# A change to a kernel

A Trainium2 kernel in raw Bass. Each change is traced through the code before it is run; then its result is given, and at the end why.

## The inputs

The reference program's inputs, by name, type and shape:

~~~text
L0_attn_x: float32 [4, 2048, 256]
L0_attn_Wq: float32 [256, 256]
L0_attn_Wk: float32 [256, 256]
L0_attn_Wv: float32 [256, 256]
L0_attn_Wb: float32 [16, 256]
L0_attn_Wo: float32 [256, 256]
L0_attn_conv_q: float32 [256, 4]
L0_attn_conv_k: float32 [256, 4]
L0_attn_conv_v: float32 [256, 4]
L0_attn_o_norm_w: float32 [16]
L0_ffn_gate_w: float32 [32, 256]
L0_ffn_gate_bias: float32 [32]
L0_ffn_expert_gate: float32 [32, 128, 256]
L0_ffn_expert_up: float32 [32, 128, 256]
L0_ffn_expert_down: float32 [32, 256, 128]
L0_ffn_shared_gate: float32 [256, 256]
L0_ffn_shared_up: float32 [256, 256]
L0_ffn_shared_down: float32 [256, 256]
L1_attn_A_log: float32 [16]
L1_attn_B: float32 [16, 256]
L1_attn_C: float32 [256, 16]
L1_attn_D: float32 [256]
L1_attn_W_delta: float32 [256, 256]
L1_attn_b_delta: float32 [256]
L1_ffn_weight: float32 [256, 256]
L1_ffn_bias: float32 [256]
~~~

## The kernel

This version passes the check below. Parts that the changes do not touch are left out, as marked.

~~~python
import concourse.bass as bass
from concourse import mybir
from contextlib import ExitStack
B, D, H, HD = 4, 256, 16, 16
P = 128
G = D // P
TB = 128
CH = 32
NC = TB // CH
N = B * TB
KC = 4
HIST = KC - 1
E, EG, TOPG, TOPK, SCALING = 32, 4, 2, 8, 2.5
EI = 128
SHARED = 2
NS = 16
# ... lines 17 to 22 stand in the diff
TAKEN = -3.0e38
LOG_EXP = "natural_log_exp_and_others"
TILE_BANKS = {"T": (3,), "GU": (4, 5, 6), "YT": (7,)}
LAG = 2
EARLY = 16
class Ring:
    def __init__(self, full, empty):
        self.full, self.empty = full, empty
        self.used, self.place, self.turn = [0] * len(full), {}, {}
    def take(self, name, i, banks):
        turn = self.turn.get(banks, 0)
        bank = banks[turn % len(banks)]
        self.turn[banks] = turn + 1
        self.place[name, i] = bank, self.used[bank]
        self.used[bank] += 1
        return self.place[name, i]
    def filled(self, engine, name, i):
        bank, use = self.place[name, i]
        engine.wait_ge(self.full[bank], use + 1)
        return bank
    def emptied(self, engine, name, i):
        bank, use = self.place[name, i]
        engine.wait_ge(self.empty[bank], use + 1)
class Steps:
    def __init__(self, sem):
        self.sem, self.n = sem, 0
    def did(self, instruction):
        instruction.then_inc(self.sem, 1)
        self.n += 1
    def wait(self, engine, back=0):
        engine.wait_ge(self.sem, self.n - back)
class Share:
    def __init__(self, run, per, of):
        self.run, self.per, self.of, self.at, self.done = run, per, of, 0, 0
    def __call__(self, weight):
        self.at += weight
        want = self.at * self.per // self.of
        self.run(want - self.done)
        self.done = want
def stages(j, NB):
    on = {s: j + ahead for s, ahead in (("A", 2), ("B", 1), ("C", 0), ("P", -1)) if 0 <= j + ahead < NB}
# ... lines 64 to 66 left out
def network_kernel(nc, x, wproj, wo, wdelta, wb_state, wgate, wc_state, wshared, wexp, wquant, sel,
                   ident, heads, mean, drow, brow, gbrow, convw, onorm, alog, bdelta, lower, out):
    T = x.shape[1]
    NB = T // TB
    HALVES = 2
    FIRST = NB * 11 // 16
    NR = 5
    CAP = B * FIRST * TB + TILE
# ... lines 75 to 83 stand in the diff
        def sb(name, shape, dt=F32):
            return ctx.enter_context(nc.sbuf_tensor(name, shape, dt))
        def sb1(name, shape, dt=F32):
            return first.enter_context(nc.sbuf_tensor(name, shape, dt))
        def sem(name):
            return ctx.enter_context(nc.semaphore(name))
        identity = sb("identity", [P, P])
        w_quant = sb("w_quant", [P, G, D])
        one_col = sb("one_col", [P, 1])
        zero_col = sb("zero_col", [P, 1])
        eps_col = sb("eps_col", [P, 1])
        eps5_col = sb("eps5_col", [P, 1])
        least_col = sb("least_col", [P, 1])
# ... lines 97 to 107 stand in the diff
        tile_no = sb("tile_no", [P, NQ])
        tab = sb("tab", [P, HALVES, P], I32)
        ztab = sb("ztab", [P, HALVES, E], I32)
        cnt = sb("cnt", [P, E])
        cnt_i = sb("cnt_i", [P, E], I32)
        ntile = sb("ntile", [P, E])
        t_incl = sb("t_incl", [P, E])
# ... lines 115 to 121 stand in the diff
        qs = sb("qs", [P, NC * D // QB, 3])
        w_proj = sb1("w_proj", [P, G, 4, D])
# ... lines 124 to 157 left out
        before = sb1("before", [P, P])
        x_res = sb1("x_res", [P, NC, D])
# ... lines 160 to 175 left out
        left = sb1("left", [P, NC, E])
        wsum = sb1("wsum", [P, NC])
# ... lines 178 to 203 stand in the diff
        xT3 = sb("xT3", [P, G, N])
        sq3 = sb("sq3", [P, 2 * G, N])
        d_all = sb("d_all", [P, TB])
        d_a = sb("d_a", [P, TB])
        d_bx = sb("d_bx", [P, TB])
# ... lines 209 to 217 left out
        ps = ctx.enter_context(nc.psum_tensor("ps", [P, 8, 512], F32))
# ... lines 219 to 224 left out
        s_xe = [sem(f"s_xe{n}") for n in range(8)]
        ring = Ring(s_xf, s_xe)
        PHASES = ("pre", "route", "tail", "quant")
        s_var, s_ln, s_std, s_off, s_xn = ({ph: sem(f"{name}_{ph}") for ph in PHASES}
# ... lines 229 to 231 left out
        s_later = sem("s_later")
# ... lines 233 to 263 left out
        s_oln = sem("s_oln")
        s_orn = sem("s_orn")
# ... lines 266 to 272 stand in the diff
        s_tabf = sem("s_tabf")
        s_tab = sem("s_tab")
        s_ztab = sem("s_ztab")
        s_zero = sem("s_zero")
        s_ends = [sem(f"s_ends{h}") for h in range(HALVES)]
        s_xt = [sem(f"s_xt{n}") for n in range(NX)]
# ... lines 279 to 293 stand in the diff
                     (w_shared[:], wshared), (bias_row[:, 0:D], brow[0:1, :]),
                     (bias_row[:, D:2 * D], brow[0:1, :]),
                     (ones_mean[:], mean), (b_delta[:], bdelta))
        later = ((qa0.rearrange("p (o d) -> p o d", d=D), wquant), (w_delta[:], wdelta), (w_bs[:], wb_state), (d_diag[:].rearrange("p k d -> p (k d)"), drow))
        later += tuple((w_cs[32 * b:32 * b + 32, :], wc_state[32 * b:32 * b + 32, b * D:(b + 1) * D])
# ... lines 299 to 301 left out
        CHUNKS = NC * NB
        SENT = 16 * NC * TOPK
# ... lines 304 to 310 left out
        def _(pe):
# ... lines 312 to 314 left out
            def into(name, i):
                bank, use = ring.take(name, i, TILE_BANKS.get(name, banks))
                if use:
                    pe.wait_ge(s_xe[bank], use)
                return bank
            def done(last, bank):
                last.then_inc(s_xf[bank], 1)
            banks = (0, 1, 2)
            def turn_rows(name, i, src, *gs):
                for g in gs or range(G):
                    bank = into(f"{name}{g}", i)
                    for c in range(NC):
                        last = pe.transpose(ps[:, bank, c * P:(c + 1) * P], src[:, c, g * P:(g + 1) * P],
                                            identity[:])
                    done(last, bank)
            def pairs(i, c):
# ... lines 331 to 333 left out
                for b in range(B):
                    for e in range(2):
                        for g in range(G):
                            at = slice(b * TB + c * CH, b * TB + (c + 1) * CH)
# ... lines 338 to 410 left out
            def attention(p, *ms):
                pe.wait_ge(s_oT, p + 1)
                for m in ms:
# ... lines 414 to 416 left out
                            last = pe.matmul(ps[:, bank, (c % 2) * D:(c % 2 + 1) * D], oT[:, k, c * P:(c + 1) * P],
                                             w_o[:, k, :], start=k == 0, stop=k == G - 1)
# ... lines 419 to 425 stand in the diff
                ring.emptied(pe, "RT1", p)
                for c in range(NC):
# ... lines 428 to 431 left out
            def shared_up(p, name, part, n):
# ... lines 433 to 435 left out
                for k in range(G):
                    at = part * G * EI + k * EI
# ... lines 438 to 457 left out
            def tables(h):
                bank = into("CN", h)
                done(pe.matmul(ps[:, bank, 0:E], ones_all[:], macc[:, NC, :], start=True, stop=True), bank)
                if h:
                    slots(2)
# ... lines 463 to 468 stand in the diff
                A, Bs, C, Ps = a is not None, b_ is not None, "C" in on, p is not None
                if C:
# ... lines 471 to 554 left out
            def turn_tile(t):
                pe.wait_ge(s_xt[t % NX], 16 * (t // NX + 1))
# ... lines 557 to 562 left out
            def up_tile(t):
# ... lines 564 to 566 left out
                for half in range(2):
                    for k in range(G):
                        at = half * G * EI + k * EI
# ... lines 570 to 579 left out
            def slots(n):
                for _ in range(n):
                    t = next(tiles, None)
                    if t is None:
                        return
                    if t < NT:
                        up_tile(t)
                    if t >= LAG:
                        down_tile(t - LAG)
                    if t + 2 < NT:
                        turn_tile(t + 2)
# ... lines 591 to 595 left out
            tiles = iter(range(NT + LAG))
# ... lines 597 to 666 left out
            def skips(i):
                for m in range(2):
                    bank = into(f"Y{m}", i)
                    for c in (2 * m, 2 * m + 1):
                        for k in range(G):
                            at = (c % 2) * D + k * P
# ... lines 673 to 692 left out
            pe.wait_ge(s_later, ALL_LATER)
# ... lines 694 to 702 left out
            share = Share(slots, SL, 22)
# ... lines 704 to 731 left out
        def _(sp):
            for dst, src in constants:
                sp.dma_start(dst, src).then_inc(s_const, 16)
            def load_x(i):
                if i:
                    sp.wait_ge(s_xn["pre"], i)
                for src, dst in by_quadrant(x[:, i * TB:(i + 1) * TB, :], x_in):
                    sp.dma_start(dst, src).then_inc(s_x, 16)
            def load_res(i):
                if i:
                    sp.wait_ge(s_x1, i)
                    sp.dma_start(x1s[i - 1], x_res[:].rearrange("p c d -> p (c d)")).then_inc(s_x1st, 16)
                    sp.wait_ge(s_x1st, 16 * i)
                if i < NB:
                    for src, dst in by_quadrant(x[:, i * TB:(i + 1) * TB, :], x_res):
                        sp.dma_start(dst, src).then_inc(s_xres, 16)
# ... lines 748 to 750 left out
            sp.wait_ge(s_init, 1)
            for h in range(HALVES):
                for n in range(E):
                    sp.dma_start(xs[h][E * CAP + n * TILE:E * CAP + (n + 1) * TILE, :]
                                 .rearrange("(p r) d -> p (r d)", r=2), zeros[:]).then_inc(s_zero, 16)
            def clear_end(h, e):
                sp.wait_ge(s_ztab, h + 1)
                at = sp.value_load(ztab[0:1, h, e:e + 1], min_val=0, max_val=ROWS - TILE)
                sp.dma_start(xs[h][bass.ds(at, TILE), :].rearrange("(p r) d -> p (r d)", r=2), zeros[:])\
                    .then_inc(s_ends[h], 16)
# ... lines 761 to 769 left out
            sp.wait_ge(s_tab, 1)
            sp.wait_ge(s_ku, CHUNKS)
            sp.wait_ge(s_pu, CHUNKS)
            sp.wait_ge(s_oev, CHUNKS)
            sp.wait_ge(s_sev, CHUNKS + 1)
            sp.wait_ge(s_zero, 16 * HALVES * E)
            sp.wait_ge(s_ends[0], 16 * E)
            sp.wait_ge(s_scat, SENT * FIRST)
            def load_tile(t):
                h, n = (0, t) if t < NTH[0] else (1, t - NTH[0])
# ... lines 780 to 785 stand in the diff
                q = 4 + n // P
                e = sp.value_load(tab[q:q + 1, h, n % P:n % P + 1], min_val=0, max_val=E - 1)
                if t >= NW:
# ... lines 789 to 838 stand in the diff
            def root(ph, i):
                nc.scalar.preload_act_table_set(LOG_EXP)
# ... lines 841 to 843 left out
                nc.scalar.activation(std[ph][:], std[ph][:], ACT.Exp, scale=-0.5).then_inc(s_std[ph], 1)
            def rows(ph, i, dst, src):
                act.wait_ge(s_off[ph], i + 1)
                for c in range(NC):
                    last = nc.scalar.activation(dst[:, c, :], src[:, c, :], ACT.Identity, bias=off[ph][:, c:c + 1],
                                                scale=std[ph][:, c:c + 1])
                last.then_inc(s_xn[ph], 1)
            def input_rows(i):
                act.wait_ge(s_prod, i)
                rows("pre", i, xn, x_in)
# ... lines 854 to 860 stand in the diff
                rows("tail", i, xa, x3[:, i % NX3])
            def empty(name, i, dst, func=ACT.Copy, **more):
                bank = ring.filled(act, name, i)
                src = ps[:, bank, :]
                if len(dst.shape) == 3:
                    src = src.rearrange("p (c d) -> p c d", c=dst.shape[1])
                nc.scalar.activation(dst, src, func, **more).then_inc(s_xe[bank], 1)
# ... lines 868 to 876 left out
            def new_rows(j, c):
# ... lines 878 to 881 left out
                nc.scalar.activation(o[:, j % 2, :, c].rearrange("p g b m -> p g (b m)"),
                                     ps[:, QP, 0:D].rearrange("p (g n) -> p g n", g=G), ACT.Copy).then_inc(s_oev, 1)
            def new_values(j, c):
# ... lines 885 to 889 left out
                nc.scalar.activation(u_sb[:], ps[:, RU, D:2 * D], ACT.Copy).then_inc(s_uev, 1)
            def history(i):
                nc.scalar.activation(raw[:, :, :, 0:HIST], raw[:, :, :, TB:TB + HIST], ACT.Copy).then_inc(s_hist, 1)
                act.wait_ge(s_hist, i + 1)
            def raws(i, *ns):
                for n in ns:
# ... lines 896 to 901 left out
                    nc.scalar.activation(raw[:, n, :, HIST:].rearrange("p b (c t) -> p b c t", c=NC), by_chunk,
                                         ACT.Copy).then_inc(s_xe[bank], 1)
            def betas(i, *gs):
                act.wait_ge(s_prod, i)
                for g in gs:
                    bank = ring.filled(act, f"PROJ{3 * G + g}", i)
                    nc.scalar.activation(beta[:, g, :].rearrange("p (b c t) -> p b c t", b=B, c=NC),
                                         ps[:, bank, :].rearrange("p (c b t) -> p b c t", c=NC, b=B), ACT.Sigmoid)\
                        .then_inc(s_xe[bank], 1)
# ... lines 911 to 917 left out
            def raised(i, *ns):
                for n in ns:
                    bank = ring.filled(act, f"NORM{n}", i)
                    nc.scalar.activation(sq[:, n, :], ps[:, bank, :], ACT.Relu, bias=less_col[:])\
                        .then_inc(s_xe[bank], 1)
            def norms(i):
# ... lines 924 to 929 left out
                for n in range(2):
                    act.wait_ge(s_nln, 2 * i + n + 1)
                    nc.scalar.activation(sq[:, G * n:G * n + G, :], sq[:, G * n:G * n + G, :], ACT.Exp,
                                         scale=-0.5).then_inc(s_norm, 1)
# ... lines 934 to 940 stand in the diff
                act.wait_ge(s_ored, p + 1)
                nc.scalar.activation(o_rs[:], o_rs[:], ACT.Ln, bias=eps_col[:], scale=1.0 / HD).then_inc(s_oln, 1)
                act.wait_ge(s_oln, p + 1)
                nc.scalar.activation(o_rs[:], o_rs[:], ACT.Exp, scale=-0.5).then_inc(s_orn, 1)
# ... lines 945 to 947 left out
            def sigmoids(p):
                bank = ring.filled(act, "LG", p)
                nc.scalar.activation(scores[:], ps[:, bank, 0:NC * E].rearrange("p (c e) -> p c e", c=NC),
                                     ACT.Sigmoid).then_inc(s_xe[bank], 1)
# ... lines 952 to 1029 left out
            def tile_in(t):
                if t >= NH:
                    ring.filled(act, "GU", t - NH)
                empty("T", t, xT2[:, t % NH].rearrange("p g n -> p (g n)"))
            def tile_gate(t):
                bank = ring.filled(act, "GU", t)
                if t >= NH:
# ... lines 1037 to 1050 stand in the diff
                    if t is None:
# ... lines 1052 to 1065 stand in the diff
            tiles = iter(range(NT + LAG))
            tile_in(0)
# ... lines 1068 to 1072 left out
            halves("RT", p, xT1, 1)
            halves("RT", p, xT1, 0)
            slots(1)
            gate(p, 0)
# ... lines 1077 to 1086 stand in the diff
                for dst, src in by_quadrant(out[:, i * TB:(i + 1) * TB, :], x3[:, i % NX3]):
                    act.dma_start(dst, src).then_inc(s_store, 16)
            def delta_turns(i):
                if i:
                    ring.filled(act, "Y1", i - 1)
                for g in range(G):
                    empty(f"XT3{g}", i, xT3[:, g, :])
            def softplus(i):
                if i:
                    ring.filled(act, "MB", i - 1)
                for g in range(G):
# ... lines 1098 to 1100 left out
                    nc.scalar.activation(sq3[:, 2 + g, :], ps[:, bank, :], ACT.Relu, bias=b_delta[:, g:g + 1])\
                        .then_inc(s_xe[bank], 1)
                nc.scalar.preload_act_table_set(LOG_EXP)
                for g in range(G):
                    act.wait_ge(s_spi, 4 * i + g + 1)
                    nc.scalar.activation(sq3[:, g, :], sq3[:, g, :], ACT.Exp, scale=-1.0).then_inc(s_spi, 1)
# ... lines 1107 to 1109 left out
            def decays(i):
# ... lines 1111 to 1114 left out
                nc.scalar.activation(d_all[:], ps[:, bank, 0:TB], ACT.Copy).then_inc(s_da, 1)
                nc.scalar.activation(d_a[:], ps[:, bank, 0:TB], ACT.Exp, scale=a_neg[:]).then_inc(s_da, 1)
            def quant_turns(i):
                if i:
                    ring.filled(act, "QO1", i - 1)
                for g in range(G):
                    empty(f"QT{g}", i, quantT[:, g, :])
# ... lines 1122 to 1129 stand in the diff
            tail_rows(0)
            slots(1)
# ... lines 1132 to 1137 left out
            share = Share(slots, SL, 22)
            for i in range(NB):
                if i:
                    quant_turns(i - 1)
                share(6)
                root("quant", i)
                if i + 1 < NB:
                    root("tail", i + 1)
# ... lines 1146 to 1153 stand in the diff
                    share(2)
                    softplus(i + 1)
                    share(3)
# ... lines 1157 to 1163 left out
            store(NB - 1)
        @block.vector
# ... lines 1166 to 1171 stand in the diff
                st.wait(dve)
                for c in range(NC):
# ... lines 1174 to 1230 left out
            V.memset(zeros[:], 0.0).then_inc(s_init, 1)
# ... lines 1232 to 1245 left out
            sI.wait(dve)
# ... lines 1247 to 1253 left out
            sI.wait(dve)
# ... lines 1255 to 1259 left out
            sI.wait(dve)
            sI.did(V.tensor_tensor(m_strict[:], m_incl[:], eye[:], ALU.subtract))
            sI.did(V.tensor_scalar(tile_no[:, 0:1], tile_no[:, 0:1], -1.0, float(P), ALU.mult, ALU.add))
            sI.did(V.tensor_scalar(ecap1[:], ecap1[:], 1.0 - CAP, None, ALU.add))
# ... lines 1264 to 1269 stand in the diff
                dve.wait_ge(s_x, 64 * (i + 1))
                norm_stats(x_in, "pre", sA)
            def pre_rows(i):
                offsets("pre", i)
            def tap(i, n, k):
# ... lines 1275 to 1278 left out
                dst = conv[:, n, :].rearrange("p (b t) -> p b t", b=B)
                last = V.scalar_tensor_tensor(dst, raw[:, n, :, k:k + TB], conv_w[:, n // G, n % G, k:k + 1], dst,
                                              ALU.mult, ALU.add)
                if k < HIST - 1:
                    sA.did(last)
                    at = sA.n
                    tapped[n] = lambda: dve.wait_ge(s_dA, at)
# ... lines 1286 to 1340 left out
            def solve(j0, j1):
                for j in range(j0, j1):
                    rows = CH - 1 - j
# ... lines 1344 to 1363 left out
            def new_state(j, c):
# ... lines 1365 to 1367 left out
                V.tensor_tensor(s_sb[:].rearrange("p g b m -> p (g b) m"),
                                ps[:, ST, 0:D].rearrange("p (n m) -> p n m", m=2 * HD),
                                s_mask[:].unsqueeze(1).broadcast_to([P, G * B, 2 * HD]), ALU.mult).then_inc(s_sev, 1)
# ... lines 1371 to 1374 left out
            def head_norm(p):
                dve.wait_ge(s_orn, p + 1)
                flat = o[:, p % 2].rearrange("p g c b m -> p (g c b m)")
                rows = flat.rearrange("p (n d) -> p n d", d=HD)
# ... lines 1379 to 1384 left out
            def residual(p):
                row = x_res[:].rearrange("p (m two) d -> p m (two d)", two=2)
                dve.wait_ge(s_xres, 64 * (p + 1))
                for m in range(2):
                    bank = ring.filled(dve, f"WO{m}", p)
                    V.tensor_tensor(row[:, m], row[:, m], ps[:, bank, :], ALU.add).then_inc(s_xe[bank], 1)
# ... lines 1391 to 1395 left out
            def choose(p):
# ... lines 1397 to 1438 left out
                for c in range(NC):
                    last = V.tensor_tensor(macc[:, c + 1, :], macc[:, c, :], took[:, c, :], ALU.add)
# ... lines 1441 to 1454 left out
            def positions(p):
                st = sP
                bank = ring.filled(dve, "RK", p)
                V.tensor_tensor(posv[:], ps[:, bank, 0:NC * E].rearrange("p (c e) -> p c e", c=NC),
                                ecap1[:].unsqueeze(1).broadcast_to([P, NC, E]), ALU.add).then_inc(s_xe[bank], 1)
# ... lines 1460 to 1477 stand in the diff
                V.tensor_tensor(h_s[:, n, :], silu_s, ps[:, bank, :], ALU.mult).then_inc(s_xe[bank], 1)
            def shared_rows(p):
                dve.wait_ge(s_xn["route"], p + 1)
                row = x_res[:].rearrange("p (m two) d -> p m (two d)", two=2)
                for m in range(2):
                    bank = ring.filled(dve, f"SD{m}", p)
                    V.tensor_tensor(row[:, m], row[:, m], ps[:, bank, :], ALU.add).then_inc(s_xe[bank], 1)
# ... lines 1485 to 1487 left out
            def tables(h):
                st = sP
                bank = ring.filled(dve, "CN", h)
                V.tensor_copy(cnt[:], ps[:, bank, 0:E]).then_inc(s_xe[bank], 1)
                st.did(V.memset(macc[:, NC, :], 0.0))
                ring.emptied(dve, "CN", h)
                V.scalar_tensor_tensor(ztab[:, h], cnt[:], -1.0, ecap1[:], ALU.add, ALU.add).then_inc(s_ztab, 1)
                st.did(V.tensor_scalar(cnt_i[:], cnt[:], float(TILE - 1), None, ALU.add))
                st.wait(dve)
# ... lines 1497 to 1506 stand in the diff
                st.did(V.tensor_tensor(cmp_t[:], upto, tile_no[:].unsqueeze(2).broadcast_to([P, NQ, E]), ALU.is_le))
                st.wait(dve)
                st.did(V.tensor_reduce(tab_f[:, 1, 0:NQ], cmp_t[:], AX.X, ALU.add))
# ... lines 1510 to 1515 left out
                st.did(V.tensor_scalar(tab_f[:, 0, 0:NQ], tab_f[:, 0, 0:NQ], float(TILE), None, ALU.mult))
                st.wait(dve)
                st.did(V.scalar_tensor_tensor(tab_f[:, 0, 0:NQ], tab_f[:, 1, 0:NQ], float(CAP), tab_f[:, 0, 0:NQ],
# ... lines 1519 to 1528 stand in the diff
                A, Bs, C, Ps = a is not None, b_ is not None, "C" in on, p is not None
                if C:
# ... lines 1531 to 1604 left out
                    new_inputs(a)
                if Ps:
# ... lines 1607 to 1626 stand in the diff
                if t >= NH:
                    ring.filled(dve, "YT", t - NH)
                V.tensor_tensor(h2[:, t % NH, :], sg2[:, t % NH, :], ps[:, bank, TILE:2 * TILE], ALU.mult)\
                    .then_inc(s_xe[bank], 1)
            def slots(n):
                for _ in range(n):
                    t = next(tiles, None)
                    if t is None:
# ... lines 1635 to 1642 stand in the diff
            residual(p)
            route_rows(p)
# ... lines 1645 to 1657 left out
            for p in range(NB):
                if p == NB - 1:
                    dve.wait_ge(s_later, ALL_LATER)
# ... lines 1661 to 1690 stand in the diff
            def tail_rows(i):
                offsets("tail", i)
            def scan(i):
                dve.wait_ge(s_da, 2 * (i + 1))
                bank = ring.filled(dve, "MB", i)
                V.tensor_tensor(d_bx[:], d_all[:], ps[:, bank, TB:2 * TB], ALU.mult).then_inc(s_xe[bank], 1)
# ... lines 1697 to 1702 left out
            def add(name, i):
                row = x3[:, i % NX3].rearrange("p (m two) d -> p m (two d)", two=2)
                for m in range(2):
                    bank = ring.filled(dve, f"{name}{m}", i)
                    V.tensor_tensor(row[:, m], row[:, m], ps[:, bank, :], ALU.add).then_inc(s_xe[bank], 1)
# ... lines 1708 to 1720 left out
            share = Share(slots, SL, 22)
# ... lines 1722 to 1758 left out
def kernel(**inputs):
# ... lines 1760 to 1775 left out
    def rows(v):
        return np.ascontiguousarray(np.broadcast_to(v, (P,) + v.shape))
# ... lines 1778 to 1814 left out
~~~

## The check

Each version is built for the chip and then run in the instruction-level simulator with its race detector on. The run must end, and the outputs must be finite and agree with the reference within bounds. A version can fail by a data race, a semaphore race, a deadlock, NaN or inf, wrong values, a read of memory that it has not written, or a refusal by the build. The simulator fills memory that was never written with NaN and refuses most reads of bytes that still belong to an earlier tile. The race detector takes semaphore waits and drains, with what follows from them, as order. Queue order serves between TensorE's matmuls and transposes, except in the row-tile case below; on another engine it does not order a compute instruction's write after an earlier compute instruction's read, whatever the distance. It also counts as data races, when nothing orders them, two engines on one PSUM bank and 32-partition quadrant, reads included; two matmuls from different row tiles of one tiling mode into one bank and quadrant; and two Pool instructions in which different Q7 cores both read or both write the same 16 partitions, the cores being counted from each operand's start partition. A wait on an engine's compute instruction covers its earlier compute instructions. Most reads of SBUF or PSUM bytes last written under another tensor's name are refused, padding included.

## Change 1, to the kernel above

~~~diff
--- before.py
+++ after.py
@@ -17,6 +17,7 @@
 QB = 32
 TILE = 256
 EW = 2 * G * EI + D
+ROW = D + 3 * TOPK
 F32, I32 = mybir.dt.float32, mybir.dt.int32
 ALU, ACT, AX = mybir.AluOpType, mybir.ActivationFunctionType, mybir.AxisListType
 STEP_MAGIC = 1.5 * 2.0 ** 20
@@ -75,9 +76,12 @@
     NTH = [B * TB * blocks * TOPK // TILE + E - 1 for blocks in (FIRST, NB - FIRST)]
     NT = sum(NTH)
     NQ = -(-max(NTH) // P)
+    NY = 4
+    SPARE = NY * TILE
     ROWS = E * CAP + E * TILE
-    xs = [nc.dram_tensor(f"scr_xs{h}", [ROWS, D], F32, kind="Internal").ap() for h in range(HALVES)]
-    ys = [nc.dram_tensor(f"scr_ys{h}", [NTH[h] * TILE, D], F32, kind="Internal").ap() for h in range(HALVES)]
+    xs = [nc.dram_tensor(f"scr_xs{h}", [ROWS, ROW], F32, kind="Internal").ap() for h in range(HALVES)]
+    ys = [nc.dram_tensor(f"scr_ys{h}", [SPARE + blocks * B * TB * TOPK, D], F32, kind="Internal").ap()
+          for h, blocks in enumerate((FIRST, NB - FIRST))]
     x1s = nc.dram_tensor("scr_x1", [NB, P, NC * D], F32, kind="Internal").ap()
     with ExitStack() as ctx:
         first = ctx.enter_context(ExitStack())
@@ -97,11 +101,13 @@
         less_col = sb("less_col", [P, 1])
         a_neg = sb("a_neg", [P, 1])
         a_log = sb("a_log", [P, 1])
-        wsel = sb("wsel", [P, NB, NC, TOPK])
         idx = sb("idx", [P, NR, NC, TOPK], I32)
-        idx_y = sb("idx_y", [P, NB, NC, TOPK], I32)
-        pos8 = sb("pos8", [P, NB, NC, TOPK])
-        steps_y = sb("steps_y", [P, HALVES, E])
+        row_ids = sb("row_ids", [P, NC, TOPK])
+        id_base = sb("id_base", [P, 1])
+        spare = sb("spare", [P, NY, 2])
+        in_tile = sb("in_tile", [P, 2])
+        place = sb("place", [P, NT, 2])
+        diag = sb("diag", [P, NQ, P])
         ones_all = sb("ones_all", [P, P])
         macc = sb("macc", [P, NC + 1, E])
         ecap1 = sb("ecap1", [P, E])
@@ -115,7 +121,7 @@
         cmp_t = sb("cmp_t", [P, NQ, E])
         mul_t = sb("mul_t", [P, NQ, E])
         tab_f = sb("tab_f", [P, 2, 4])
-        zeros = sb("zeros", [P, 2 * D])
+        zeros = sb("zeros", [P, 2 * ROW])
         bias_row = sb("bias_row", [1, 2 * D])
         ones_mean = sb("ones_mean", [P, 2 * NS])
         b_delta = sb("b_delta", [P, G])
@@ -178,26 +184,28 @@
         gw = sb1("gw", [P, NC, E])
         took = sb1("took", [P, NC, E])
         posv = sb1("posv", [P, NC, E])
-        xn_r = sb1("xn_r", [P, NR, NC, D])
+        xn_r = sb1("xn_r", [P, NR, NC, ROW])
         silu_s = sq_o[:, 0:N]
         oh1 = tu[:, 1].rearrange("p i k -> p (i k)").rearrange("p (c k e) -> p c k e", c=NC, k=TOPK)
         first.close()
-        NX, NW, NY, NX3, NH = 6, 6, 4, 4, 3
+        NX, NW, NX3, NH, NRT = 6, 6, 4, 3, 16
         SL = (NTH[1] + LAG - 30) // (FIRST - 2)
-        xt = sb("xt", [P, NX, 2, D])
+        xt = sb("xt", [P, NX, 2, ROW])
         wr = sb("wr", [P, NW, EW])
         xT2 = sb("xT2", [P, NH, G, TILE])
         sg2 = sb("sg2", [P, NH, TILE])
         h2 = sb("h2", [P, NH, TILE])
         y2 = sb("y2", [P, NY, 2, D])
-        oh2 = sb("oh2", [P, NC, TOPK, E])
-        sum2 = sb("sum2", [P, NC, TOPK])
+        hit = sb("hit", [P, 2, TOPK])
+        hit_of = sb("hit_of", [P, 2, 2, TOPK])
+        of_row = sb("of_row", [P, NRT, 2, 2])
+        idx_t = sb("idx_t", [P, NRT, 2], I32)
         w_delta = sb("w_delta", [P, G, D])
         w_bs = sb("w_bs", [P, G, 2 * NS])
         w_cs = sb("w_cs", [P, D])
         d_diag = sb("d_diag", [P, G, P])
         NG = 6
-        yg = sb("yg", [P, NG, TOPK, D])
+        yg = sb("yg", [P, NG, TOPK + 1, D])
         x3 = sb("x3", [P, NX3, NC, D])
         xa = sb("xa", [P, NC, D])
         xq = sb("xq", [P, NC, D])
@@ -266,7 +274,8 @@
         s_on = sem("s_on")
         s_took = sem("s_took")
         s_idx = sem("s_idx")
-        s_idx_y = sem("s_idx_y")
+        s_diag = sem("s_diag")
+        s_route = sem("s_route")
         s_x1 = sem("s_x1")
         s_scat = sem("s_scat")
         s_dA, s_dB, s_dP, s_dT = (sem(f"s_d{n}") for n in "ABPT")
@@ -279,15 +288,14 @@
         s_wr = [sem(f"s_wr{n}") for n in range(NW)]
         s_2s = sem("s_2s")
         s_ys = [sem(f"s_ys{n}") for n in range(NY)]
-        s_x3 = [sem(f"s_x3{n}") for n in range(NX3)]
-        s_yg = [sem(f"s_yg{n}") for n in range(4)]
+        s_yg = [sem(f"s_yg{n}") for n in range(NG)]
         s_comb = sem("s_comb")
         s_spi = sem("s_spi")
         s_sp = sem("s_sp")
         s_da = sem("s_da")
         s_hs = sem("s_hs")
         s_store = sem("s_store")
-        s_d3, s_dq = sem("s_d3"), sem("s_dq")
+        s_d3, s_dq, s_dR = sem("s_d3"), sem("s_dq"), sem("s_dR")
         constants = ((identity[:], ident), (a_log[:], alog),
                      (o_norm[:], onorm), (w_proj[:], wproj), (conv_w[:], convw), (ones_head[:], heads),
                      (w_o[:], wo), (w_gate[:], wgate), (gbias_row[:], gbrow), (lower_tri[:], lower),
@@ -419,7 +427,7 @@
                     done(last, bank)
             def route_turn(p, g):
                 pe.wait_ge(s_xn["route"], p + 1)
-                turn_rows("RT", p, xn_r[:, p % NR], g)
+                turn_rows("RT", p, xn_r[:, p % NR, :, 0:D], g)
             def logits(p):
                 bank = into("LG", p)
                 ring.emptied(pe, "RT0", p)
@@ -463,6 +471,10 @@
                 pe.wait_ge(s_tabf, h + 1)
                 bank = into("TB", h)
                 done(pe.transpose(ps[0:8, bank, 0:P], tab_f[:].rearrange("p w q -> p (w q)"), identity[:]), bank)
+                pe.wait_ge(s_diag, h + 1)
+                bank = into("BC", h)
+                done(pe.matmul(ps[:, bank, 0:NQ * P], ones_all[:], diag[:].rearrange("p q n -> p (q n)"),
+                               start=True, stop=True), bank)
             for j in range(-2, NB):
                 on = stages(j, NB)
                 a, b_, p = on.get("A"), on.get("B"), on.get("P")
@@ -780,6 +792,7 @@
                 at = sp.value_load(tab[n // P:n // P + 1, h, n % P:n % P + 1], min_val=0, max_val=ROWS - TILE)
                 if t >= NX:
                     ring.filled(sp, "T", t - NX)
+                    sp.wait_ge(s_route, t - NX + 1)
                 sp.dma_start(xt[:, t % NX].rearrange("p r d -> p (r d)"),
                              xs[h][bass.ds(at, TILE), :].rearrange("(p r) d -> p (r d)", r=2))\
                     .then_inc(s_xt[t % NX], 16)
@@ -789,50 +802,94 @@
                     ring.filled(sp, "YT", t - NW)
                 sp.dma_start(wr[:, t % NW, :], wexp[bass.ds(e, 1), :, :].rearrange("o p w -> p (o w)"))\
                     .then_inc(s_wr[t % NW], 16)
-            for t in range(NT):
-                if t == NTH[0]:
-                    sp.wait_ge(s_ends[1], 16 * E)
-                    sp.wait_ge(s_scat, SENT * NB)
-                load_tile(t)
-                if t == EARLY + 8:
-                    load_res(NB)
-                    for dst, src in later:
-                        sp.dma_start(dst, src).then_inc(s_later, 16)
-                if t % 4 == 3 and 0 <= t // 4 - EARLY // 2 < E:
-                    clear_end(1, t // 4 - EARLY // 2)
+            def slots(n):
+                for _ in range(n):
+                    t = next(tiles, None)
+                    if t is None:
+                        return
+                    if t == NTH[0]:
+                        sp.wait_ge(s_ends[1], 16 * E)
+                        sp.wait_ge(s_scat, SENT * NB)
+                    load_tile(t)
+                    if t == EARLY + 8:
+                        load_res(NB)
+                        for dst, src in later:
+                            sp.dma_start(dst, src).then_inc(s_later, 16)
+                    if t % 4 == 3 and 0 <= t // 4 - EARLY // 2 < E:
+                        clear_end(1, t // 4 - EARLY // 2)
+            def load_rows(n):
+                if n >= CHUNKS:
+                    return
+                i, c = n // NC, n % NC
+                h = int(i >= FIRST)
+                if n == NC * FIRST:
+                    slots(NT)
+                if n in (0, NC * FIRST):
+                    for m in range(NY):
+                        sp.wait_ge(s_ys[m], 32 * (-(-(sum(NTH[:h + 1]) - m) // NY)))
+                if n >= NG:
+                    sp.wait_ge(s_comb, n - NG + 1)
+                at = SPARE + (n - h * NC * FIRST) * P * TOPK
+                sp.dma_start(yg[:, n % NG, 0:TOPK, :].rearrange("p k d -> p (k d)"),
+                             ys[h][at:at + P * TOPK, :].rearrange("(p k) d -> p (k d)", k=TOPK))\
+                    .then_inc(s_yg[n % NG], 16)
+                sp.dma_start(yg[:, n % NG, TOPK, :], x1s[i][:, c * D:(c + 1) * D]).then_inc(s_yg[n % NG], 16)
+            def combined(i, c, run):
+                load_rows(NC * i + c + NG)
+                run(2)
+            tiles = iter(range(NT))
+            slots(NTH[0] + 9 + NX)
+            for n in range(NG):
+                load_rows(n)
+            share = Share(slots, SL, 22)
+            for c in range(NC):
+                combined(0, c, slots)
+                slots(1)
+            slots(2)
+            combined(1, 0, slots)
+            combined(1, 1, slots)
+            slots(3)
+            for i in range(NB):
+                share(1)
+                if i + 1 < NB:
+                    combined(i + 1, 2, share)
+                    combined(i + 1, 3, share)
+                share(11)
+                if i + 2 < NB:
+                    share(1)
+                    combined(i + 2, 0, share)
+                    combined(i + 2, 1, share)
+                share(1)
             sp.wait_ge(s_store, 64 * NB)
         @block.gpsimd
         def _(pool):
-            for i in range(NB):
-                pool.wait_ge(s_idx, i + 1)
+            def send_rows(i, c, k):
+                if c == 0 and k == 0:
+                    pool.wait_ge(s_idx, i + 1)
+                sent = (NC * i + c) * TOPK + k
+                if sent:
+                    pool.wait_ge(s_scat, 16 * sent)
+                nc.gpsimd.indirect_dma_start(
+                    xs[int(i >= FIRST)][:, :], bass.IndirectOffsetOnAxis(idx[:, i % NR, c, k:k + 1], 0),
+                    xn_r[:, i % NR, c, :], None).then_inc(s_scat, 16)
+            def store_tile(t):
+                pool.wait_ge(s_route, t + 1)
+                ring.emptied(pool, "YT", t)
+                if t >= 2:
+                    pool.wait_ge(s_ys[(t - 2) % NY], 32 * ((t - 2) // NY + 1))
+                for r in range(2):
+                    nc.gpsimd.indirect_dma_start(
+                        ys[int(t >= NTH[0])][:, :], bass.IndirectOffsetOnAxis(idx_t[:, t % NRT, r:r + 1], 0),
+                        y2[:, t % NY, r, :], None).then_inc(s_ys[t % NY], 16)
+            BESIDE = 3
+            for i in range(NB - BESIDE):
                 for c in range(NC):
                     for k in range(TOPK):
-                        sent = (NC * i + c) * TOPK + k
-                        if sent:
-                            pool.wait_ge(s_scat, 16 * sent)
-                        nc.gpsimd.indirect_dma_start(
-                            xs[int(i >= FIRST)][:, :], bass.IndirectOffsetOnAxis(idx[:, i % NR, c, k:k + 1], 0),
-                            xn_r[:, i % NR, c, :], None).then_inc(s_scat, 16)
-            pool.wait_ge(s_idx_y, NB)
-            fetched = 0
-            for i in range(NB):
-                h = int(i >= FIRST)
-                if i in (0, FIRST):
-                    for n in range(NY):
-                        pool.wait_ge(s_ys[n], 16 * (-(-(sum(NTH[:h + 1]) - n) // NY)))
-                for c in range(NC):
-                    n = NC * i + c
-                    if n >= NG:
-                        pool.wait_ge(s_comb, n - NG + 1)
-                    for k in range(TOPK):
-                        landed = fetched - 2
-                        if landed >= 0:
-                            pool.wait_ge(s_yg[landed % 4], 16 * (landed // 4 + 1))
-                        nc.gpsimd.indirect_dma_start(
-                            yg[:, n % NG, k, :], None,
-                            ys[h][:, :], bass.IndirectOffsetOnAxis(idx_y[:, i, c, k:k + 1], 0))\
-                            .then_inc(s_yg[fetched % 4], 16)
-                        fetched += 1
+                        send_rows(i, c, k)
+            for t in range(NT):
+                store_tile(t)
+                if t < BESIDE * NC * TOPK:
+                    send_rows(NB - BESIDE + t // (NC * TOPK), t // TOPK % NC, t % TOPK)
         @block.scalar
         def _(act):
             CONV_ORDER = (2, 3, 0, 1, 4, 5)
@@ -854,7 +911,7 @@
             def route_rows(p):
                 if p >= NR:
                     act.wait_ge(s_scat, SENT * (p - NR + 1))
-                rows("route", p, xn_r[:, p % NR], x_res)
+                rows("route", p, xn_r[:, p % NR, :, 0:D], x_res)
             def tail_rows(i):
                 if i:
                     ring.filled(act, "XT31", i - 1)
@@ -934,7 +991,7 @@
             def squares(p):
                 act.wait_ge(s_oev, NC * (p + 1))
                 if p:
-                    act.wait_ge(s_idx, p)
+                    ring.emptied(act, "SU1", p - 1)
                 nc.scalar.activation(sq_o[:], o[:, p % 2].rearrange("p g c b m -> p (g c b m)"), ACT.Square).then_inc(s_osq, 1)
             def inverses(p):
                 nc.scalar.preload_act_table_set(LOG_EXP)
@@ -1037,14 +1094,14 @@
                     ring.emptied(act, "GU", t - NH)
                 nc.scalar.activation(sg2[:, t % NH, :], ps[:, bank, 0:TILE], ACT.Silu).then_inc(s_2s, 1)
             def tile_out(t):
+                act.wait_ge(s_route, t + 1)
                 if t >= NY:
-                    act.wait_ge(s_ys[t % NY], 16 * (t // NY))
-                empty("YT", t, y2[:, t % NY].rearrange("p r d -> p (r d)"))
-            def store_tile(t):
-                h, n = (0, t) if t < NTH[0] else (1, t - NTH[0])
-                ring.emptied(act, "YT", t)
-                act.dma_start(ys[h][n * TILE:(n + 1) * TILE, :].rearrange("(p r) d -> p (r d)", r=2),
-                              y2[:, t % NY].rearrange("p r d -> p (r d)")).then_inc(s_ys[t % NY], 16)
+                    act.wait_ge(s_ys[t % NY], 32 * (t // NY))
+                bank = ring.filled(act, "YT", t)
+                for r in range(2):
+                    last = nc.scalar.activation(y2[:, t % NY, r, :], ps[:, bank, r * D:(r + 1) * D], ACT.Copy,
+                                                scale=of_row[:, t % NRT, r, 1:2])
+                last.then_inc(s_xe[bank], 1)
             def slots(n):
                 for _ in range(n):
                     t = next(tiles, None)
@@ -1052,14 +1109,10 @@
                         return
                     if t < NT:
                         tile_gate(t)
-                    if t > LAG:
-                        store_tile(t - LAG - 1)
                     if t >= LAG:
                         tile_out(t - LAG)
                     if t + 2 < NT:
                         tile_in(t + 2)
-                    if t == NT + LAG - 1:
-                        store_tile(t - LAG)
             p = NB - 1
             squares(p)
             inverses(p)
@@ -1077,10 +1130,6 @@
             gate(p, 1)
             sigmoids(p)
             slots(NTH[0] - 6)
-            def load_x3(i):
-                if i >= NX3:
-                    act.wait_ge(s_store, 64 * (i - NX3 + 1))
-                act.dma_start(x3[:, i % NX3].rearrange("p c d -> p (c d)"), x1s[i]).then_inc(s_x3[i % NX3], 16)
             def store(i):
                 ring.emptied(act, "QO0", i)
                 ring.emptied(act, "QO1", i)
@@ -1122,8 +1171,6 @@
             for g in range(G):
                 bank = ring.filled(act, f"WQ{g}", 0)
                 nc.scalar.activation(w_quant[:, g, :], ps[:, bank, 0:D], ACT.Copy).then_inc(s_xe[bank], 1)
-            load_x3(0)
-            load_x3(1)
             slots(21)
             root("tail", 0)
             slots(1)
@@ -1146,8 +1193,6 @@
                 share(2)
                 if i + 1 < NB:
                     tail_rows(i + 1)
-                if i + 2 < NB:
-                    load_x3(i + 2)
                 share(2)
                 if i + 1 < NB:
                     delta_turns(i + 1)
@@ -1166,6 +1211,7 @@
         def _(dve):
             V = nc.vector
             sA, sB, sP, sT, s3, sQ, sI = (Steps(s) for s in (s_dA, s_dB, s_dP, s_dT, s_d3, s_dq, s_init))
+            sR = Steps(s_dR)
             def norm_stats(src, ph, st):
                 for c in range(NC):
                     st.did(V.bn_stats(stats[ph][:, c, :], src[:, c, :]))
@@ -1264,6 +1310,21 @@
             sI.wait(dve)
             for n in range(1, NQ):
                 sI.did(V.tensor_scalar(tile_no[:, n:n + 1], tile_no[:, 0:1], float(n * P), None, ALU.add))
+            sI.did(V.tensor_scalar(id_base[:], tile_no[:, 0:1], float(TOPK), float(SPARE - 1), ALU.mult, ALU.add))
+            for c in range(NC):
+                sI.did(V.tensor_tensor_scan(row_ids[:, c, :], ones_all[:, 0:TOPK], ones_all[:, 0:TOPK], zero_col[:],
+                                            ALU.mult, ALU.add))
+            for r in range(2):
+                for n in range(NY):
+                    sI.did(V.tensor_scalar(spare[:, n, r:r + 1], tile_no[:, 0:1], 2.0, float(n * TILE + r),
+                                           ALU.mult, ALU.add))
+                sI.did(V.tensor_scalar(in_tile[:, r:r + 1], tile_no[:, 0:1], 2.0, float(r + 1), ALU.mult, ALU.add))
+            sI.wait(dve)
+            for c in range(NC):
+                sI.did(V.tensor_scalar(row_ids[:, c, :], row_ids[:, c, :], float(c * P * TOPK), None, ALU.add))
+            sI.wait(dve)
+            flat_ids = row_ids[:].rearrange("p c k -> p (c k)")
+            sI.did(V.tensor_tensor(flat_ids, flat_ids, id_base[:].broadcast_to([P, NC * TOPK]), ALU.add))
             sI.wait(dve)
             dve.sem_inc(s_ready, 1)
             def pre_means(i):
@@ -1460,18 +1521,24 @@
                 ring.emptied(dve, "RK", p)
                 st.did(V.tensor_tensor(posv[:], posv[:], took[:], ALU.mult))
                 st.wait(dve)
+                if p >= NR:
+                    dve.wait_ge(s_scat, SENT * (p - NR + 1))
                 for c in range(NC):
-                    st.did(V.max(pos8[:, p, c, :], posv[:, c, :]))
-                st.wait(dve)
-                V.tensor_scalar(idx[:, p % NR], pos8[:, p], -1.0, None, ALU.add).then_inc(s_idx, 1)
+                    st.did(V.max(xn_r[:, p % NR, c, D:D + TOPK], posv[:, c, :]))
             def weights(p):
                 st = sP
+                pos8, ids, w8 = (xn_r[:, p % NR, :, D + n * TOPK:D + (n + 1) * TOPK] for n in range(3))
+                first_id = float((p - (FIRST if p >= FIRST else 0)) * NC * P * TOPK)
+                st.wait(dve)
+                st.did(V.tensor_scalar(ids, row_ids[:], first_id, None, ALU.add))
                 st.did(V.tensor_tensor(oh1, posv[:].unsqueeze(2).broadcast_to([P, NC, TOPK, E]),
-                                       pos8[:, p].unsqueeze(3).broadcast_to([P, NC, TOPK, E]), ALU.is_equal))
+                                       pos8.unsqueeze(3).broadcast_to([P, NC, TOPK, E]), ALU.is_equal))
                 st.wait(dve)
                 st.did(V.tensor_tensor(oh1, oh1, gw[:].unsqueeze(2).broadcast_to([P, NC, TOPK, E]), ALU.mult))
                 st.wait(dve)
-                st.did(V.tensor_reduce(wsel[:, p], oh1, AX.X, ALU.add))
+                st.did(V.tensor_reduce(w8, oh1, AX.X, ALU.add))
+                st.wait(dve)
+                V.tensor_scalar(idx[:, p % NR], pos8, -1.0, None, ALU.add).then_inc(s_idx, 1)
             def gated(p, n):
                 ring.emptied(dve, f"SG{n}", p)
                 bank = ring.filled(dve, f"SU{n}", p)
@@ -1497,10 +1564,7 @@
                 st.did(V.tensor_scalar(cnt_i[:], cnt_i[:], 8, None, ALU.logical_shift_right))
                 st.wait(dve)
                 st.did(V.tensor_copy(ntile[:], cnt_i[:]))
-                st.did(V.memset(steps_y[:, h, 0:1], 0.0))
-                st.wait(dve, 1)
-                st.did(V.tensor_scalar(steps_y[:, h, 1:], ntile[:, 0:E - 1], float(TILE), -float(CAP),
-                                       ALU.mult, ALU.add))
+                st.wait(dve)
                 st.did(V.tensor_tensor_scan(t_incl[:], ones_all[:, 0:E], ntile[:], zero_col[:], ALU.mult, ALU.add))
                 st.wait(dve)
                 upto = t_incl[:].unsqueeze(1).broadcast_to([P, NQ, E])
@@ -1519,10 +1583,20 @@
                                               ALU.mult, ALU.add))
                 st.wait(dve)
                 V.tensor_scalar(tab_f[:, 1, 0:NQ], tab_f[:, 1, 0:NQ], float(E - 1), None, ALU.min).then_inc(s_tabf, 1)
+                V.tensor_tensor(diag[:], identity[:].unsqueeze(1).broadcast_to([P, NQ, P]),
+                                tab_f[:, 0, 0:NQ].unsqueeze(2).broadcast_to([P, NQ, P]), ALU.mult).then_inc(s_diag, 1)
                 bank = ring.filled(dve, "TB", h)
                 V.tensor_copy(tab[0:8, h], ps[0:8, bank, 0:P]).then_inc(s_xe[bank], 1)
                 ring.emptied(dve, "TB", h)
                 dve.sem_inc(s_tab, 1)
+                bank = ring.filled(dve, "BC", h)
+                t0 = sum(NTH[:h])
+                st.did(V.tensor_scalar(place[:, t0:t0 + NTH[h], 0], ps[:, bank, 0:NTH[h]], in_tile[:, 0:1], None,
+                                       ALU.add))
+                V.tensor_scalar(place[:, t0:t0 + NTH[h], 1], ps[:, bank, 0:NTH[h]], in_tile[:, 1:2], None,
+                                ALU.add).then_inc(s_xe[bank], 1)
+                st.wait(dve)
+                ring.emptied(dve, "BC", h)
             for j in range(-2, NB):
                 on = stages(j, NB)
                 a, b_, p = on.get("A"), on.get("B"), on.get("P")
@@ -1607,20 +1681,21 @@
                     shared_rows(p)
                 if "H" in on:
                     tables(on["H"])
-            def rows_of_y(p):
-                h = int(p >= FIRST)
-                st = s3
-                shape = [P, NC, TOPK, E]
-                st.did(V.tensor_tensor(oh2[:], pos8[:, p].unsqueeze(3).broadcast_to(shape),
-                                       ecap1[:].unsqueeze(1).unsqueeze(1).broadcast_to(shape), ALU.is_ge))
-                st.wait(dve)
-                st.did(V.tensor_tensor(oh2[:], oh2[:], steps_y[:, h].unsqueeze(1).unsqueeze(1).broadcast_to(shape),
-                                       ALU.mult))
-                st.wait(dve)
-                st.did(V.tensor_reduce(sum2[:], oh2[:], AX.X, ALU.add))
-                st.wait(dve)
-                V.scalar_tensor_tensor(idx_y[:, p], sum2[:], -1.0, pos8[:, p], ALU.add, ALU.add)\
-                    .then_inc(s_idx_y, 1)
+            def route_tile(t):
+                st = sR
+                dve.wait_ge(s_xt[t % NX], 16 * (t // NX + 1))
+                if t >= NRT:
+                    dve.wait_ge(s_ys[t % NY], 32 * ((t - NRT) // NY + 1))
+                said = xt[:, t % NX, :, D:ROW].rearrange("p r (w k) -> p r w k", w=3)
+                st.did(V.tensor_tensor(hit[:], said[:, :, 0, :], place[:, t].unsqueeze(2).broadcast_to([P, 2, TOPK]),
+                                       ALU.is_equal))
+                st.wait(dve)
+                st.did(V.tensor_tensor(hit_of[:], said[:, :, 1:3, :], hit[:].unsqueeze(2)
+                                       .broadcast_to([P, 2, 2, TOPK]), ALU.mult))
+                st.wait(dve)
+                st.did(V.tensor_reduce(of_row[:, t % NRT], hit_of[:], AX.X, ALU.add))
+                st.wait(dve)
+                V.tensor_tensor(idx_t[:, t % NRT], of_row[:, t % NRT, :, 0], spare[:, t % NY], ALU.max).then_inc(s_route, 1)
             def tile_step(t):
                 dve.wait_ge(s_2s, t + 1)
                 bank = ring.place["GU", t][0]
@@ -1635,8 +1710,12 @@
                         return
                     if t < NT:
                         tile_step(t)
+                    if t + 2 < NT:
+                        route_tile(t + 2)
             p = NB - 1
             tiles = iter(range(NT + LAG))
+            route_tile(0)
+            route_tile(1)
             head_sums(p)
             head_norm(p)
             slots(2)
@@ -1661,30 +1740,18 @@
                     V.tensor_tensor(d_diag[:], d_diag[:], identity[:].unsqueeze(1).broadcast_to([P, G, P]), ALU.mult)\
                         .then_inc(s_skip, 1)
                     quantize(qa0, qb0, qc0, G * D // QB, sQ, slots).then_inc(s_wqr, 1)
-                rows_of_y(p)
                 slots((NTH[0] - EARLY) // NB)
             slots((NTH[0] - EARLY) % NB - 6)
-            def combine(i, c, k0=0, k1=TOPK):
+            def combine(i, c):
                 n = NC * i + c
-                for way in range(4):
-                    dve.wait_ge(s_yg[way], 16 * TOPK // 4 * (n + 1))
-                if c == 0 and k0 == 0:
-                    dve.wait_ge(s_x3[i % NX3], 16 * (i // NX3 + 1))
-                row = x3[:, i % NX3, c, :]
-                for k in range(k0, k1):
-                    if k:
-                        s3.wait(dve)
-                    last = V.scalar_tensor_tensor(row, yg[:, n % NG, k, :], wsel[:, i, c, k:k + 1], row,
-                                                  ALU.mult, ALU.add)
-                    if k < TOPK - 1:
-                        s3.did(last)
-                if k1 == TOPK:
-                    last.then_inc(s_comb, 1)
+                dve.wait_ge(s_yg[n % NG], 32 * (n // NG + 1))
+                if c == 0 and i >= NX3:
+                    dve.wait_ge(s_store, 64 * (i - NX3 + 1))
+                V.tensor_reduce(x3[:, i % NX3, c, :], yg[:, n % NG].rearrange("p k d -> p d k"), AX.X, ALU.add)\
+                    .then_inc(s_comb, 1)
             def combine_between(i, c, run=slots):
-                combine(i, c, 0, TOPK // 2)
-                run(1)
-                combine(i, c, TOPK // 2)
-                run(1)
+                combine(i, c)
+                run(2)
             def tail_means(i):
                 dve.wait_ge(s_comb, NC * (i + 1))
                 norm_stats(x3[:, i % NX3], "tail", s3)
~~~

### Trace

1. Hunks in order.
- Constants: `ROW = D + 3*TOPK` = 280.
- DRAM: `xs` rows are ROW wide. `ys` becomes SPARE (1024) spare rows plus one row per (token, k).
- Persistent SBUF: `wsel`, `idx_y`, `pos8`, `steps_y` go. `row_ids`, `id_base`, `spare`, `in_tile`, `place`, `diag` come. `zeros` is 560 wide.
- Phase SBUF: `xn_r` and `xt` rows are 280. `hit`, `hit_of`, `of_row`, `idx_t` are new, `oh2` and `sum2` go, `yg` has 9 rows per slot.
- Semaphores: `s_diag`, `s_route`, `s_dR`, six `s_yg`; `s_x3` and `s_idx_y` go.
- PE: `xn_r` sliced to 0:D; a new "BC" bank and matmul.
- SP: `s_route` wait, tile loads in `slots`, new `load_rows`.
- Pool: `send_rows`, `store_tile`.
- ACT: `squares` wait, scaled `tile_out`, no tile store or x3 load.
- DVE: id constants, routing fields, `place`, `route_tile`, one-reduce `combine`.

2. Id constants. `cmp_t` compares `upto` with `tile_no`, so column 0 holds p. `id_base` = 8p + 1023. The scan of ones from `zero_col` gives 1..8, `c*1024` is added, then `id_base`: 1024 + 8p + k + 1024c with k from 0. `sI.wait(dve)` stands between each write and its reader. `spare[n,r]` = 256n + 2p + r is below 1024. `in_tile[r]` = 2p + r + 1.

3. Routing fields. `V.max` writes columns 256..263, ids go to 264..271 and weights to 272..279. `weights` opens with `st.wait(dve)`, and another wait precedes the `idx` write that increments `s_idx`. Is the scatter's 280-wide read fully written and ordered? Columns 0:256 come from ACT before PE's turns, logits and ranking; the rest precedes `s_idx`. Reuse at p=5 waits `s_scat >= SENT*1` in `positions` and in `route_rows`. PE reads only 0:D, disjoint from DVE's columns. Closed.

4. Operand rank: `pos8` is now a strided [4][8] with a zero-step E, three free dimensions. `gw...broadcast_to([P, NC, TOPK, E])` already needs three. `hit_of`'s operands also have three, in SBUF. Legal.

5. Tables. Does `diag` read finished data? `tab_f[:,0]` is followed by `st.wait(dve)`. ones.T @ diag gives column q*128+n = tab[n,q], the start of tile q*128+n. With NB=16 as a trial, FIRST=11, NTH=(207,111), NQ=2, so 256 columns fit one bank; `tab_f` has four columns, so NQ cannot pass 4 and 512 still fits. PE waits `s_diag` before reading. At h=1, `diag` and `tab_f` are rewritten after DVE took "BC",0 as filled. `place` is finished by `st.wait` and `ring.emptied(dve, "BC", h)`. One extra turn keeps the rule that an item waits for the item three back, so the shift of banks adds no cycle by itself.

6. Does a hit find the right slot? `posv` is e*CAP+1+rank and the row lies at `pos8 - 1`; `place` is start + 2p + r + 1, equal exactly for the row's own k. A zeroed row has pos 0 and `place` is at least 1, so no hit: id 0, weight 0. `ALU.max` then picks the spare row. A tile spans 256 rows and `clear_end` zeroes 256 from cnt, so no unwritten row is loaded. `zeros` is 2*280, matching "(p r) d".

7. `route_tile` hazards. `hit` is rewritten for t+1 after the multiply was waited for; `hit_of` after the reduce was waited for. `of_row` and `idx_t` slots return at t=16, with `s_ys[0] >= 32`: tile 0's two stores have landed, and Pool had waited for "YT",0 emptied, so ACT's scale read is done. t=17 waits on `s_ys[1]`. `xt` reload waits `s_route, t - NX + 1`, which covers the tag read.

8. Stores. Tile 4 uses `s_ys[0]`; Pool at tile 2 waited `s_ys[0] >= 32`, so no early completion of tile 4 can fill tile 0's count. ACT at t=4 waits 32 before rewriting `y2[0]`. Tiles t and t-1 in flight write different ids or different spare blocks. Could the detector count any two indirect writes as overlapping? The old `clear_end(1)` and Pool's scatters to `xs[1]` were also on different engines, with no printed wait between them, so actual rows are what matter. Indices within one DMA are unique, as the Trainium skill's DMA page demands of scatters.

9. Pool order. For t<96 the sends are blocks 13, 14, 15. Does any producer need them sooner? The largest printed wait is SENT*(15-5+1), eleven blocks, and thirteen are sent first. SP's `SENT * NB` comes at t=207, after store 95. Block 15 at t=64 waits `s_idx` 16, produced in DVE's last phase-one block among the early tiles. No cycle.

10. Early `route_tile(0)` stands before `head_sums(p)`. SP needs `s_sev`, `s_oev`, `s_ku` for all chunks and `s_scat` for 11 blocks; the C stage ends inside the j loop, so DVE's wait does not block SP.

11. SP's combined schedule. 222 loads come first, then rows 0..5 after `s_ys[m] >= 32*ceil((207-m)/4)`, the exact store counts. Row 6 waits `s_comb` 1. SP stays six tiles ahead where DVE needs two. At n=44 SP, from combine (9,2), loads all remaining tiles. DVE then has rows 39..43 loaded. By SP's own counts DVE's slots stand at 237 before the loop, plus 81 over nine rounds = 318; the last two run in round 9 before combine (11,0), where the share reached is 17*9//22 = 6. Weights sum 1+2+2+11+1+2+2+1 = 22. DVE's own schedule lines are left out, but nothing printed makes a cycle.

12. Combine. A row load adds 32 to `s_yg[n%6]`; the wait is `32*(n//NG+1)`, and the next load waits for `s_comb`. Row 8 of the slot is `x1s`, stored and waited for at t=24. The reduce over 9 gives residual plus the weighted sum. `x3` reuse waits `s_store, 64*(i-3)`, replacing the removed `load_x3` wait.

13. `squares` now waits for "SU1" emptied, the last printed read of `silu_s`, the alias of `sq_o`. Another scratch use of `sq_o` in `choose` would be in left-out lines.

14. Overlay. `xn_r` belongs to the closed stack. `yg` and `x3` are written only after `SENT * NB`. New small buffers lie 52352 to 52928 bytes into the second region, right after `y2`, and are written early. Which first-phase tensor lies there is left out. Space: persistent falls about 2.4 KB and the second phase rises about 3.3 KB; the total cannot be formed.

15. Weighing. No printed line gives a fault. The riskiest access is DVE's reuse of `idx_t`/`of_row` slots beside Pool and ACT, closed by `dve.wait_ge(s_ys[t % NY], 32 * ((t - NRT) // NY + 1))`. The remaining risk is the hidden overlay under the early `hit` writes, which would be a race. The forecast is a pass.

Verdict before the run: it passes the check (chance of passing: 75 in 100).

### Result

The version failed with a semaphore race.

~~~text
SemaphoreRace: Activation (I-51156) increments semaphore 221:s_store from 512 to 528 and is not ordered after DVE (I-62017)'s wait for it >= 512, which can be met by Activation (I-51093) (incremented it to 464), Activation (I-51094) (incremented it to 480), Activation (I-51095) (incremented it to 496), Activation (I-51096) (incremented it to 512) and also by Activation (I-51094) (incremented it to 480), Activation (I-51095) (incremented it to 496), Activation (I-51096) (incremented it to 512) and this update: on hardware the wait may pass after either.
~~~

## Trying a fix

In `combine(11, 0)` DVE waits for `s_store` >= 64 * (11 - 4 + 1) = 512, the four 16-count DMAs of each of stores 0 to 7. Activation's update from 512 to 528 is the first DMA of store 8. `store` never waits for its predecessor's DMAs, and DMAs from one queue do not complete in order, so that update can stand in for one of store 7's. The removed `load_x3` made ACT itself wait on `s_store`; the change moved the wait to DVE. Earlier blocks were likely ordered through the tile slots, which are used up in round 9. A repair can order store i after DVE's wait or after the full count of store i-1. A wait inside `store` does the latter for every block, without depending on left-out schedule lines.

~~~diff
--- before.py
+++ after.py
@@ -1132,4 +1132,6 @@
             slots(NTH[0] - 6)
             def store(i):
+                if i:
+                    act.wait_ge(s_store, 64 * i)
                 ring.emptied(act, "QO0", i)
                 ring.emptied(act, "QO1", i)
~~~

Before store i issues, all 64 * i counts have landed, so each DVE threshold, a multiple of 64, can be met only by the stores it names. The new wait depends only on DMAs already issued, so it closes no cycle, and it takes no memory. The `s_ys`, `s_yg` and `s_xt` waits were recounted and their next increments are ordered. What remains is a later fault hidden by this one, in the last rounds or the overlay. Chance of passing: 86 in 100.

The patched version passed the check.

The run confirms that making store i wait for `64 * i` removes the race, with no deadlock or second fault; the patched version was not run on a chip. It cures the fault but gives up any overlap between the DMAs of consecutive stores. The remark that tile slots ordered earlier blocks is a guess at left-out lines. No other printed place needs mending.

## Why change 1 failed

The Trainium skill's DMA page gives the rule: DMAs in flight that share a semaphore can satisfy a wait early, so a total short of all their increments does not say which have landed. Before the change, ACT could issue no later store until its own wait in `load_x3` had passed. A chip could be harmed (not run): 7 % 4 = 11 % 4 = 3, so the reduce could overwrite `x3` rows that block 7's store is still reading.

The trace in hindsight. Step 12 went wrong: "`x3` reuse waits `s_store, 64*(i-3)`, replacing the removed `load_x3` wait." The count is right, but the equivalence was assumed: the new wait is on DVE and does not hold back store 8. In the failing version `store` waits only for `QO0` and `QO1` of its own block, and no printed line holds store 8 behind DVE's wait in `combine(11, 0)` or behind the full count of store 7. Asking which other DMAs could fill the count would have raised the fault.

Step 8 asked exactly that question of `s_ys`, and it was not repeated for `s_store`. Step 15 then wrote "No printed line gives a fault", though `store` and `combine` are both printed, and its forecast of a pass was wrong. It called the remaining risk a hidden overlay, which the patched version's pass does not bear out.

Step 14's growth of the second phase is also off: 1152 + 576 + 6144 - 4224 = 3648 bytes per partition, whatever NB is, not about 3.3 KB. That changes no verdict.

To carry over. When a change moves a wait on a DMA semaphore from the issuing engine to another, check whether a later DMA on that semaphore can be issued before the wait passes and before all the DMAs that the wait counts have landed. Being ordered after either one is enough. A correct count does not show which DMAs met it.
